# A change to a kernel

A Trainium2 kernel in raw Bass. Each change is traced through the code before it is run; then its result is given, and at the end why.

## The inputs

From the reference program:

~~~python
kernel_name = 'mk_dlrm_tower_d1_rec_r8_8a80e6'
~~~

The reference program's inputs, by name, type and shape:

~~~text
r_bottom_output: float32 [2048, 128]
ids: int32 [2048, 26]
tbl_0: float32 [12500, 128]
tbl_1: float32 [125000, 128]
tbl_2: float32 [1250, 128]
tbl_3: float32 [12500, 128]
tbl_4: float32 [1250, 128]
tbl_5: float32 [12500, 128]
tbl_6: float32 [12500, 128]
tbl_7: float32 [1250, 128]
tbl_8: float32 [1250, 128]
tbl_9: float32 [1000, 128]
tbl_10: float32 [12500, 128]
tbl_11: float32 [12500, 128]
tbl_12: float32 [1250, 128]
tbl_13: float32 [1250, 128]
tbl_14: float32 [12500, 128]
tbl_15: float32 [1250, 128]
tbl_16: float32 [12500, 128]
tbl_17: float32 [1250, 128]
tbl_18: float32 [1250, 128]
tbl_19: float32 [1250, 128]
tbl_20: float32 [1250, 128]
tbl_21: float32 [1000, 128]
tbl_22: float32 [1000, 128]
tbl_23: float32 [1250, 128]
tbl_24: float32 [1000, 128]
tbl_25: float32 [1250, 128]
W_top1: float32 [479, 512]
b_top1: float32 [512]
W_top2: float32 [512, 256]
b_top2: float32 [256]
W_top3: float32 [256, 1]
~~~

## The kernel

This version passes the check below.

~~~python
import concourse.bass as bass
from concourse import mybir
from contextlib import ExitStack
import numpy as np
P = 128
BATCH = 2048
TABLES = 26
NF = TABLES + 1
TABLE_ROWS = [12500, 125000, 1250, 12500, 1250, 12500, 12500, 1250, 1250, 1000, 12500, 12500, 1250, 1250,
              12500, 1250, 12500, 1250, 1250, 1250, 1250, 1000, 1000, 1250, 1000, 1250]
H1, H2 = 512, 256
NT = BATCH // P
Q = 4
G = P // Q
FP = 32
HP = 125
HOT = [9, 2, 21, 4, 22, 7, 8, 24, 12, 13]
ODD_A, ODD_B = [2, 4, 8, 12], [2, 6, 10]
EVEN_A, EVEN_B = [0, 3, 7, 11, 14], [0, 2, 5, 9, 13]
STARTS = [ODD_A, ODD_A, ODD_B, ODD_B, EVEN_A, EVEN_A, EVEN_A, [0, 2, 6, 10, 14], EVEN_B, EVEN_B]
NHOT = len(HOT)
CUT = [TABLE_ROWS[t] // HP for t in HOT]
COLD = [t for t in range(TABLES) if t not in HOT]
NCOLD = len(COLD)
ORDER = [t + 1 for t in COLD] + [t + 1 for t in HOT] + [0]
BOT = NF - 1
GROUP = 4
NGROUP = NCOLD // GROUP
RING = 4
EXTRA = {0: 1, 1: 1, 14: 1, 15: 1}
GATHERS = [(t, g) for t in range(NT) for g in range(NGROUP + EXTRA.get(t, 0))]
ROWS_RING = 10
LOADED = [8, 9, 7, 4, 5, 6, 0, 1, 2, 3]
RAW_AT = ["E0", "E1", "E2", "W2", "GR", "HT", "W2", "W1", "H1", "W1"]
def blocks():
    out = []
    for n in range(NHOT):
        picked = [t for t in range(NT) if GROUP * EXTRA.get(t, 0) <= n]
        for s, e in zip(STARTS[n], STARTS[n][1:] + [NT]):
            tiles = sorted([t for t in picked if s <= t < e], key=lambda t: t % RING)
            out.append((n, s, tiles))
        assert sorted(t for b in out if b[0] == n for t in b[2]) == picked
    return out
FIRST = [(n, s, tiles) for n, s, tiles in blocks() if s == 0]
FIRST.sort(key=lambda b: LOADED.index(b[0]))
LATER = sorted([b for b in blocks() if b[1] > 0], key=lambda b: (b[1], LOADED.index(b[0])))
PICKS = FIRST + LATER
NPICK = len(PICKS)
FIRST_PICK = [next(p for p, b in enumerate(PICKS) if b[0] == n) for n in LOADED]
assert FIRST_PICK == sorted(FIRST_PICK)
CHUNKS = [[2 * c, 2 * c + 1] for c in range(7)] + [[14], [15]]
CHUNK_OF = {t: c for c, tiles in enumerate(CHUNKS) for t in tiles}
CN = 2 * P
LAST = len(CHUNKS) - 1
SHIFTS = 14
KI = NF // 3
K = KI * SHIFTS
def w1_rows():
    row = {}
    for i in range(NF):
        for j in range(i + 1, NF):
            row[(i, j)] = len(row)
    parts = [[-1] * P for _ in range(3)]
    for i in range(NF):
        for shift in range(1, SHIFTS + 1):
            a, b = (i, i + shift) if i + shift < NF else (i + 1, i + shift - NF)
            if a < NF and (i + shift < NF or shift < SHIFTS):
                parts[i // KI][i % KI * SHIFTS + shift - 1] = row[tuple(sorted((ORDER[a], ORDER[b])))]
    assert sorted(r for part in parts for r in part if r >= 0) == list(range(len(row)))
    return parts + [[len(row) + d for d in range(P)]]
def part(c):
    at = P if c == LAST else 0
    return (c - 1 if c == LAST else c) % 2, slice(at, at + P * len(CHUNKS[c]))
def columns_of(c):
    return [P * t + G * q + g for q in range(Q) for t in CHUNKS[c] for g in range(G)]
def dlrm_tower(nc, bottom, ids, hot_ids, tables, w1, b1, w2, b2, w3, scratch, out):
    F32 = mybir.dt.float32
    F32R = mybir.dt.float32r
    I32 = mybir.dt.int32
    U32 = mybir.dt.uint32
    ALU = mybir.AluOpType
    ACT = mybir.ActivationFunctionType
    with ExitStack() as ctx:
        def sb(name, shape, dt=F32):
            return ctx.enter_context(nc.sbuf_tensor(name, shape, dt))
        def psum(name, shape):
            return ctx.enter_context(nc.psum_tensor(name, shape, F32))
        def sem(name):
            return ctx.enter_context(nc.semaphore(name))
        idx_all = sb("idx_all", [P, len(GATHERS), GROUP], U32)
        rows = sb("rows", [P, ROWS_RING, GROUP, P])
        hot_hi = [sb(f"hot_hi_{n}", [HP, CUT[n], P], F32R) for n in range(NHOT)]
        hot_lo = [sb(f"hot_lo_{n}", [HP, CUT[n], P], F32R) for n in range(NHOT)]
        hot_idf = sb("hot_idf", [P, RING * P], F32R)
        onehot = sb("onehot", [HP, 3, 4, RING * P], F32R)
        rowid = {c: sb(f"rowid_{c}", [HP, c]) for c in sorted(set(CUT))}
        hotT = sb("hotT", [P, NHOT, RING * P + 4])
        embT = sb("embT", [P, P, FP])
        botT = sb("botT", [P, 2, CN])
        gram = sb("gram", [P, NF, 2 * G])
        zT = sb("zT", [P, 3, CN])
        h1T = sb("h1T", [P, H1 // P, CN])
        h2T = sb("h2T", [P, H2 // P, CN])
        ysb = sb("ysb", [P, 2, 2 * G])
        w1_sb = sb("w1_sb", [P, 4, H1])
        w2_sb = sb("w2_sb", [P, H1 // P, H2])
        w3_sb = sb("w3_sb", [P, H2 // P])
        b1_sb = sb("b1_sb", [P, H1 // P])
        b2_sb = sb("b2_sb", [P, H2 // P])
        ident = sb("ident", [P, P])
        identR = sb("identR", [P, P], F32R)
        emb_flat = embT[0:HP, :, :].rearrange("p b f -> p (b f)")
        RAW = {"E0": emb_flat[:, 0:1280], "E1": emb_flat[:, 1280:2560], "E2": emb_flat[:, 2560:3840],
               "W1": w1_sb[0:HP, :, :].rearrange("p c n -> p (c n)"),
               "W2": w2_sb[0:HP, :, :].rearrange("p c n -> p (c n)"),
               "H1": h1T[0:HP, :, :].rearrange("p c n -> p (c n)"),
               "GR": gram[0:HP, :, :].rearrange("p j g -> p (j g)"),
               "HT": hotT[0:HP, 0:GROUP, :].rearrange("p n b -> p (n b)")}
        raw = [RAW[RAW_AT[k]][:, 0:CUT[n] * P] for k, n in enumerate(LOADED)]
        hot_int = zT[0:NPICK, 0:2, :].rearrange("p c n -> p (c n)").bitcast(I32)
        featP = psum("featP", [P, 3, 512])
        idsP = psum("idsP", [P, 2, 512])
        workP = psum("workP", [P, 3, 512])
        ids_in = sem("ids_in")
        hot_ids_in = sem("hot_ids_in")
        table_in = [sem(f"table_in_{s}") for s in sorted(set(RAW_AT))]
        bottom_in = [sem(f"bottom_in_{b}") for b in range(2)]
        weights_in = sem("weights_in")
        ident_zero = sem("ident_zero")
        ident_ready = sem("ident_ready")
        rowid_ready = sem("rowid_ready")
        idf_zero = sem("idf_zero")
        consts_ready = sem("consts_ready")
        hi_ready = sem("hi_ready")
        hi_shown = sem("hi_shown")
        lo_ready = sem("lo_ready")
        rows_in = [sem(f"rows_in_{s}") for s in range(ROWS_RING)]
        spread_done = sem("spread_done")
        onehot_ready = sem("onehot_ready")
        onehot_used = sem("onehot_used")
        feat_full = sem("feat_full")
        feat_free = sem("feat_free")
        emb_staged = sem("emb_staged")
        work_full = sem("work_full")
        work_act = sem("work_act")
        work_dve = sem("work_dve")
        gram_out = sem("gram_out")
        z_in = [sem(f"z_in_{b}") for b in range(2)]
        y_stored = [sem(f"y_stored_{b}") for b in range(2)]
        def tower_steps(t):
            steps = []
            for c, tiles in enumerate(CHUNKS[:LAST - 2]):
                if t == tiles[-1] + 1:
                    steps += [("hidden1", c, 0)]
                if t == tiles[-1] + 2:
                    steps += [("hidden1", c, 1)] + ([("hidden2", c, 0), ("y", c, 0)] if c < LAST - 3 else [])
            return steps
        def turns(t):
            return [("turn", t, g) for g in range(NGROUP + EXTRA.get(t, 0))]
        def picks_from(t):
            return [("pick", p, 0) for p in range(NPICK) if PICKS[p][1] == t]
        def window(t):
            picks = [x for x in picks_from(t + 1) if t != 1 or x not in picks_from(2)[:2]]
            tower = tower_steps(t)
            late = [x for x in tower if x[0] == "y"]
            tower = [x for x in tower if x[0] != "y"]
            steps = []
            if t % 2 == 0:
                steps = picks + tower
            else:
                while picks or tower:
                    steps += picks[:1] + tower[:1]
                    picks, tower = picks[1:], tower[1:]
            steps, middle = steps[:-1], steps[-1:]
            rows = turns(t)
            if len(steps) == 2:
                return rows[:2] + steps[:1] + rows[2:] + steps[1:] + [("gram", t, 0)] + middle + [("gram", t, 1)] + late
            mixed = []
            while len(rows) > 2:
                mixed += rows[:1] + steps[:1]
                rows, steps = rows[1:], steps[1:]
            return mixed + rows + steps + [("gram", t, 0)] + middle + [("gram", t, 1)] + late
        def first_window():
            picks, rows = picks_from(0), turns(0)
            steps = []
            for k, x in enumerate(picks):
                steps += [x] + (rows[k // 2:k // 2 + 1] if k % 2 == 1 else [])
            first, second = picks_from(2)[:2]
            return steps + rows[len(picks) // 2:] + [("gram", 0, 0), first, ("gram", 0, 1), second]
        def last_windows():
            c = LAST - 3
            rows = turns(NT - 2)
            steps = rows[:2] + [("hidden2", c, 0)] + rows[2:] + [("gram", NT - 2, 0), ("y", c, 0), ("gram", NT - 2, 1)]
            rows = turns(NT - 1)
            steps += rows[:3] + [("hidden1", c + 1, 0)] + rows[3:] + [("hidden1", c + 1, 1)]
            steps += [("gram", NT - 1, 0), ("gram", NT - 1, 1)]
            steps += [("hidden2", c + 1, 0), ("hidden1", c + 2, 0), ("y", c + 1, 0), ("hidden1", c + 2, 1),
                      ("hidden2", c + 2, 0), ("y", c + 2, 0)]
            return steps + [("hidden1", LAST, 0), ("hidden1", LAST, 1), ("hidden2", LAST, 0), ("y", LAST, 0)]
        STEPS = first_window() + [x for t in range(1, NT - 2) for x in window(t)] + last_windows()
        STAGE_AFTER = {t: max([STEPS.index(("gram", t - 1, 1))] + [STEPS.index(("pick", p, 0)) for p in range(NPICK)
                                                                   if PICKS[p][1] <= t and t in PICKS[p][2]])
                       for t in range(1, NT)}
        FEAT = {x: k for k, x in enumerate(x for x in STEPS if x[0] in ("pick", "turn"))}
        WORK = {x: k for k, x in enumerate(x for x in STEPS if x[0] in ("gram", "hidden1", "hidden2", "y"))}
        ON_DVE = [x for x in WORK if x[0] == "hidden2" or x[0] in ("gram", "hidden1") and x[2] == 1
                  or x == ("hidden1", LAST - 2, 0)]
        ON_ACT = [x for x in WORK if x not in ON_DVE]
        PARTS = [[(0, 4), (4, 8)] if CUT[b[0]] == 8 else [(0, 4), (4, 7), (7, 10)] for b in PICKS]
        CHUNK = [(p, k) for p in range(NPICK) for k in range(len(PARTS[p]))]
        def feat_at(step):
            return FEAT[step] % 3
        def work_at(step):
            return WORK[step] % 3
        def wait_work_copied(eng, step):
            if step in ON_DVE:
                eng.wait_ge(work_dve, ON_DVE.index(step) + 1)
            else:
                eng.wait_ge(work_act, ON_ACT.index(step) + 1)
        block = ctx.enter_context(nc.Block())
        def write_products(eng, c, strips):
            n = G * len(CHUNKS[c])
            lines = scratch[c % 2, 0:(NF + 1) * NF * Q * n].rearrange("(i j q g) -> q i j g", j=NF, q=Q, g=n)
            for q in strips:
                eng.dma_start(lines[q], gram[32 * q:32 * q + NF + 1, :, 0:n]).then_inc(gram_out, 16)
        def read_pairs(eng, c, parts):
            n = G * len(CHUNKS[c])
            eng.wait_ge(gram_out, 16 * Q * (c + 1))
            for kt in parts:
                at = (kt * KI * (NF + 1) + 1) * Q * n
                src = scratch[c % 2, at:at + KI * (NF + 1) * Q * n].rearrange("(i s x) -> i s x", i=KI, x=Q * n)
                eng.dma_start(zT[0:K, kt, part(c)[1]], src[:, 0:SHIFTS, :]).then_inc(z_in[c % 2], 16)
        @block.sync
        def _(sp):
            sp.dma_start(idx_all[:], ids).then_inc(ids_in, 16)
            sp.dma_start(hot_int, hot_ids).then_inc(hot_ids_in, 16)
            def load_bottom(c):
                at = P * CHUNKS[c][0]
                sp.dma_start(botT[:, c % 2, :], bottom[:, at:at + CN]).then_inc(bottom_in[c % 2], 16)
            def load_table(k):
                n = LOADED[k]
                src = tables[HOT[n]].rearrange("(p c) d -> p (c d)", p=HP)
                for a, b in ((0, 112), (112, HP)):
                    sp.dma_start(raw[k][a:b, :], src[a:b, :]).then_inc(
                        table_in[sorted(set(RAW_AT)).index(RAW_AT[k])], 16)
            for k in range(NHOT):
                if RAW_AT[k] in RAW_AT[:k]:
                    sp.wait_ge(lo_ready, max(i for i in range(k) if RAW_AT[i] == RAW_AT[k]) + 1)
                load_table(k)
                if k == 4:
                    load_bottom(0)
            load_bottom(1)
            sp.wait_ge(lo_ready, NHOT)
            sp.dma_start(w1_sb[:], w1.rearrange("(c p) n -> p c n", p=P)).then_inc(weights_in, 16)
            sp.dma_start(w2_sb[:], w2.rearrange("(c p) n -> p c n", p=P)).then_inc(weights_in, 16)
            for dst, src in ((w3_sb, w3), (b1_sb, b1), (b2_sb, b2)):
                sp.dma_start(dst[:], src).then_inc(weights_in, 16)
            def regroup(c):
                shared = c == LAST
                for u in range(2):
                    wait_work_copied(sp, ("gram", CHUNKS[c][-1], u))
                write_products(sp, c, range(2) if shared else range(Q))
                if c > 0:
                    sp.wait_ge(work_full, WORK[("hidden1", c - 2 if shared else c - 1, 1)] + 1)
                read_pairs(sp, c, range(2) if shared else range(3))
            def store(c):
                n, at = len(CHUNKS[c]), P * CHUNKS[c][0]
                wait_work_copied(sp, ("y", c, 0))
                sp.dma_start(out[0:1, at:at + n * P].rearrange("o (r q g) -> (o q) r g", r=n, q=Q),
                             ysb[0:97:32, c % 2, 0:n * G].rearrange("q (r g) -> q r g", r=n)).then_inc(y_stored[c % 2], 16)
            for step in STEPS:
                kind, x, y = step
                if kind == "gram" and y == 1 and x == CHUNKS[CHUNK_OF[x]][-1]:
                    regroup(CHUNK_OF[x])
                elif kind == "hidden1" and y == 1 and x + 2 < LAST:
                    sp.wait_ge(work_full, WORK[step] + 1)
                    load_bottom(x + 2)
                elif kind == "y":
                    store(x)
            for b in range(2):
                sp.wait_ge(y_stored[b], 16 * len(CHUNKS[b::2]))
        @block.gpsimd
        def _(pool):
            nc.gpsimd.memset(ident[:], 0.0).then_inc(ident_zero, 1)
            pool.wait_ge(ident_zero, 1)
            nc.gpsimd.affine_select(out=ident[:], in_=ident[:], compare_op=ALU.not_equal, fill=1.0, base=0,
                                    pattern=[[-1, P]], channel_multiplier=1).then_inc(ident_ready, 1)
            for c in rowid:
                nc.gpsimd.iota(rowid[c][:], [[1, c]], base=0, channel_multiplier=c,
                               allow_small_or_imprecise_dtypes=True).then_inc(rowid_ready, 1)
            pool.wait_ge(ids_in, 16)
            for k, (t, g) in enumerate(GATHERS):
                slot = k % ROWS_RING
                if k >= ROWS_RING:
                    before = GATHERS[k - ROWS_RING]
                    pool.wait_ge(feat_full, FEAT[("turn", before[0], before[1])] + 1)
                for m in range(GROUP):
                    nc.gpsimd.indirect_dma_start(
                        rows[:, slot, m, :], None, tables[(COLD + HOT)[GROUP * g + m]],
                        bass.IndirectOffsetOnAxis(ap=idx_all[:, k, m:m + 1], axis=0),
                    ).then_inc(rows_in[slot], 16)
        def copy(eng, dst, src):
            return nc.vector.tensor_copy(dst, src) if eng is nc.vector else nc.scalar.copy(dst, src)
        def wait_onehot_used(eng, j):
            p, k = CHUNK[j]
            if k == len(PARTS[p]) - 1:
                eng.wait_ge(feat_full, FEAT[("pick", p, 0)] + 1)
            else:
                eng.wait_ge(onehot_used, sum(1 for a, b in CHUNK[:j + 1] if b < len(PARTS[a]) - 1))
        def copy_work(eng, step):
            kind, x, y = step
            b = work_at(step)
            if kind == "gram":
                at = G * CHUNKS[CHUNK_OF[x]].index(x) + (G // 2) * y
                return copy(eng, gram[:, :, at:at + G // 2],
                            workP[:, b, 0:(G // 2) * NF].rearrange("p (g j) -> p j g", j=NF))
            n = len(CHUNKS[x]) * P
            if kind == "y":
                return copy(eng, ysb[:, x % 2, 0:n // Q], workP[:, b, 0:n // Q])
            for k in range(2):
                o = 2 * y + k
                dst = (h1T if kind == "hidden1" else h2T)[:, o, 0:n]
                bias = (b1_sb if kind == "hidden1" else b2_sb)[:, o:o + 1]
                src = workP[:, b, k * CN:k * CN + n]
                if eng is nc.vector:
                    op = nc.vector.tensor_scalar(dst, src, bias, 0.0, ALU.add, ALU.max)
                else:
                    op = nc.scalar.activation(dst, src, ACT.Relu, bias=bias)
            return op
        def wait_before_copy(eng, step):
            kind, x, y = step
            eng.wait_ge(work_full, WORK[step] + 1)
            if kind == "gram":
                c = CHUNK_OF[x]
                if x == CHUNKS[c][0] and c > 0:
                    eng.wait_ge(gram_out, 16 * Q * c)
            elif kind == "y":
                if x >= 2:
                    eng.wait_ge(y_stored[x % 2], 16 * (x // 2))
            else:
                eng.wait_ge(weights_in, 16 * 5)
        @block.vector
        def _(dve):
            nc.vector.memset(hot_idf[:].bitcast(F32), 0.0).then_inc(idf_zero, 1)
            dve.wait_ge(ident_ready, 1)
            nc.vector.tensor_copy(identR[:], ident[:]).then_inc(consts_ready, 1)
            dve.wait_ge(hot_ids_in, 16)
            dve.wait_ge(idf_zero, 1)
            nc.vector.tensor_copy(hot_idf[0:NPICK, :], hot_int).then_inc(consts_ready, 1)
            dve.wait_ge(rowid_ready, len(rowid))
            def make_onehot(p):
                n, _, tiles = PICKS[p]
                cols = len(tiles) * P
                dve.wait_ge(spread_done, p + 1)
                for k, (lo, hi) in enumerate(PARTS[p]):
                    j = CHUNK.index((p, k))
                    if j >= 3:
                        wait_onehot_used(dve, j - 3)
                    nc.vector.tensor_tensor(
                        onehot[:, j % 3, 0:hi - lo, 0:cols],
                        idsP[0:HP, p % 2, 0:cols].unsqueeze(1).to_broadcast([HP, hi - lo, cols]),
                        rowid[CUT[n]][:, lo:hi].unsqueeze(2).to_broadcast([HP, hi - lo, cols]),
                        ALU.is_equal).then_inc(onehot_ready, 1)
            def make_lo(k):
                n = LOADED[k]
                if k < len(FIRST):
                    dve.wait_ge(hi_shown, k + 1)
                    hi = workP[0:HP, :, :].rearrange("p b n -> p (b n)")[:, 0:CUT[n] * P]
                else:
                    dve.wait_ge(hi_ready, k + 1)
                    hi = hot_hi[n][:].bitcast(F32).rearrange("p c d -> p (c d)")
                nc.vector.tensor_tensor(hot_lo[n][:].rearrange("p c d -> p (c d)"), raw[k], hi,
                                        ALU.subtract).then_inc(lo_ready, 1)
                if k == 2:
                    dve.wait_ge(lo_ready, 3)
                    nc.vector.memset(embT[:, :, NF:FP], 0.0).then_inc(consts_ready, 1)
            make_onehot(0)
            make_lo(0)
            for step in STEPS:
                kind, x, y = step
                if kind == "pick" and x + 1 in FIRST_PICK:
                    make_lo(FIRST_PICK.index(x + 1))
                if kind == "pick" and x + 1 < NPICK:
                    make_onehot(x + 1)
                elif step in ON_DVE:
                    wait_before_copy(dve, step)
                    copy_work(nc.vector, step).then_inc(work_dve, 1)
        @block.scalar
        def _(act):
            def make_hi(k):
                n = LOADED[k]
                s = sorted(set(RAW_AT)).index(RAW_AT[k])
                act.wait_ge(table_in[s], 32 * RAW_AT[:k + 1].count(RAW_AT[k]))
                nc.scalar.copy(hot_hi[n][:].rearrange("p c d -> p (c d)"), raw[k]).then_inc(hi_ready, 1)
                if k >= len(FIRST):
                    return
                act.wait_ge(hi_ready, k + 1)
                if k > 0:
                    act.wait_ge(lo_ready, k)
                nc.scalar.copy(workP[0:HP, :, :].rearrange("p b n -> p (b n)")[:, 0:CUT[n] * P],
                               hot_hi[n][:].bitcast(F32).rearrange("p c d -> p (c d)")).then_inc(hi_shown, 1)
            def copy_pick(p):
                n, begin, tiles = PICKS[p]
                step = ("pick", p, 0)
                if max(tiles) >= RING:
                    act.wait_ge(emb_staged, max(tiles) - RING + 1)
                act.wait_ge(feat_full, FEAT[step] + 1)
                a = 0
                while a < len(tiles):
                    b = a + 1
                    while b < len(tiles) and tiles[b] % RING == tiles[b - 1] % RING + 1:
                        b += 1
                    at = tiles[a] % RING * P
                    op = nc.scalar.copy(hotT[:, n, at:at + (b - a) * P], featP[:, feat_at(step), a * P:b * P])
                    a = b
                op.then_inc(feat_free, 1)
            def copy_turn(t, g):
                step = ("turn", t, g)
                act.wait_ge(feat_full, FEAT[step] + 1)
                nc.scalar.copy(embT[:, :, GROUP * g:GROUP * (g + 1)],
                               featP[:, feat_at(step), :].rearrange("p (f b) -> p b f", f=GROUP)
                               ).then_inc(feat_free, 1)
            def stage(t):
                c = CHUNK_OF[t]
                m = len(CHUNKS[c])
                act.wait_ge(feat_free, 1 + max(FEAT[("pick", p, 0)] for p in range(NPICK) if t in PICKS[p][2]))
                half, cols = part(c)
                act.wait_ge(bottom_in[half], 16 * ((c - (c == LAST)) // 2 + 1))
                if t > 0:
                    act.wait_ge(work_full, WORK[("gram", t - 1, 1)] + 1)
                at = t % RING * P
                for a in range(GROUP * EXTRA.get(t, 0), NHOT, GROUP):
                    b = min(a + GROUP, NHOT)
                    nc.scalar.copy(embT[:, :, NCOLD + a:NCOLD + b],
                                   hotT[:, a:b, at:at + P].rearrange("p f b -> p b f"))
                nc.scalar.copy(embT[:, :, BOT].rearrange("p (q g) -> p q g", q=Q),
                               botT[:, half, cols].rearrange("p (q r g) -> p q r g", q=Q, r=m)
                               [:, :, CHUNKS[c].index(t), :]).then_inc(emb_staged, 1)
            for k in range(2):
                make_hi(k)
            for step in STEPS:
                kind, x, y = step
                if kind == "pick":
                    if x + 2 in FIRST_PICK:
                        make_hi(FIRST_PICK.index(x + 2))
                    copy_pick(x)
                elif kind == "turn":
                    if x == y == 0:
                        act.wait_ge(lo_ready, 3)
                    copy_turn(x, y)
                elif step in ON_ACT:
                    wait_before_copy(act, step)
                    copy_work(nc.scalar, step).then_inc(work_act, 1)
                for t in range(1, NT):
                    if STEPS.index(step) == STAGE_AFTER[t]:
                        stage(t)
                if step == ("gram", NT - 1, 1):
                    for u in range(2):
                        wait_work_copied(act, ("gram", NT - 1, u))
                    write_products(act, LAST, range(2, Q))
                    act.wait_ge(work_full, WORK[("hidden1", LAST - 2, 1)] + 1)
                    read_pairs(act, LAST, range(2, 3))
                if step == ("pick", len(FIRST) - 1, 0):
                    stage(0)
        @block.tensor
        def _(pe):
            pe.wait_ge(ident_ready, 1)
            pe.wait_ge(consts_ready, 2)
            def spread_ids(p):
                if p >= 2:
                    pe.wait_ge(onehot_ready, sum(len(PARTS[a]) for a in range(p - 1)))
                cols = len(PICKS[p][2]) * P
                nc.tensor.matmul(idsP[:, p % 2, 0:cols], identR[:, p:p + 1].to_broadcast([P, P]),
                                 hot_idf[:, 0:cols],
                                 start=True, stop=True).then_inc(spread_done, 1)
            def wait_feat_free(step):
                if FEAT[step] >= 3:
                    pe.wait_ge(feat_free, FEAT[step] - 2)
            def wait_work_free(step):
                if WORK[step] >= 3:
                    for before, k in WORK.items():
                        if k == WORK[step] - 3:
                            wait_work_copied(pe, before)
            def pick(p):
                n, _, tiles = PICKS[p]
                step = ("pick", p, 0)
                wait_feat_free(step)
                if p in FIRST_PICK:
                    pe.wait_ge(lo_ready, LOADED.index(n) + 1)
                acc = featP[:, feat_at(step), 0:len(tiles) * P]
                for k, (lo, hi) in enumerate(PARTS[p]):
                    j = CHUNK.index((p, k))
                    pe.wait_ge(onehot_ready, j + 1)
                    for c in range(lo, hi):
                        columns = onehot[:, j % 3, c - lo, 0:len(tiles) * P]
                        nc.tensor.matmul(acc, hot_hi[n][:, c, :], columns, start=c == 0, stop=False)
                        last = nc.tensor.matmul(acc, hot_lo[n][:, c, :], columns, start=False, stop=c == CUT[n] - 1)
                        if c == CUT[n] - 1:
                            last.then_inc(feat_full, 1)
                        elif c == hi - 1:
                            last.then_inc(onehot_used, 1)
                if p + 2 < NPICK:
                    spread_ids(p + 2)
            def turn(t, g):
                step = ("turn", t, g)
                wait_feat_free(step)
                k = GATHERS.index((t, g))
                pe.wait_ge(rows_in[k % ROWS_RING], 16 * GROUP * (k // ROWS_RING + 1))
                for m in range(GROUP):
                    last = nc.tensor.transpose(featP[:, feat_at(step), m * P:(m + 1) * P],
                                               rows[:, k % ROWS_RING, m, :], ident[:])
                last.then_inc(feat_full, 1)
            def gram_unit(t, u):
                step = ("gram", t, u)
                wait_work_free(step)
                if u == 0:
                    if t == 0:
                        pe.wait_ge(consts_ready, 3)
                        pe.wait_ge(lo_ready, len(FIRST))
                    pe.wait_ge(feat_free, FEAT[("turn", t, NGROUP + EXTRA.get(t, 0) - 1)] + 1)
                    pe.wait_ge(emb_staged, t + 1)
                for m in range(G // 2):
                    for q in range(Q):
                        b = G * q + (G // 2) * u + m
                        last = nc.tensor.matmul(workP[32 * q:32 * q + 32, work_at(step), m * NF:(m + 1) * NF],
                                                embT[:, b, :], embT[:, b, 0:NF], start=True, stop=True)
                    if m == G // 2 - 1:
                        last.then_inc(work_full, 1)
            def hidden1(c, y):
                step = ("hidden1", c, y)
                n = len(CHUNKS[c]) * P
                half, cols = part(c)
                wait_work_free(step)
                if y == 0:
                    pe.wait_ge(weights_in, 16 * 5)
                    pe.wait_ge(bottom_in[half], 16 * ((c - (c == LAST)) // 2 + 1))
                for k in range(2):
                    col = slice((2 * y + k) * P, (2 * y + k + 1) * P)
                    acc = workP[:, work_at(step), k * CN:k * CN + n]
                    nc.tensor.matmul(acc, w1_sb[:, 3, col], botT[:, half, cols], start=True, stop=False)
                    if y == k == 0:
                        pe.wait_ge(z_in[c % 2], 16 * 3 * (c // 2 + 1))
                    for kt in range(3):
                        last = nc.tensor.matmul(acc, w1_sb[0:K, kt, col], zT[0:K, kt, cols],
                                                start=False, stop=kt == 2)
                        if k == 1 and kt == 2:
                            last.then_inc(work_full, 1)
            def hidden2(c):
                step = ("hidden2", c, 0)
                n = len(CHUNKS[c]) * P
                wait_work_free(step)
                wait_work_copied(pe, ("hidden1", c, 0))
                wait_work_copied(pe, ("hidden1", c, 1))
                for o in range(H2 // P):
                    acc = workP[:, work_at(step), o * CN:o * CN + n]
                    for k in range(H1 // P):
                        last = nc.tensor.matmul(acc, w2_sb[:, k, o * P:(o + 1) * P], h1T[:, k, 0:n],
                                                start=k == 0, stop=k == H1 // P - 1)
                        if o == H2 // P - 1 and k == H1 // P - 1:
                            last.then_inc(work_full, 1)
            def result(c):
                step = ("y", c, 0)
                m = len(CHUNKS[c]) * P // Q
                wait_work_free(step)
                wait_work_copied(pe, ("hidden2", c, 0))
                for q in range(Q):
                    for o in range(H2 // P):
                        last = nc.tensor.matmul(workP[32 * q:32 * q + 32, work_at(step), 0:m],
                                                w3_sb[:, o:o + 1].to_broadcast([P, 32]),
                                                h2T[:, o, q * m:(q + 1) * m], start=o == 0, stop=o == 1)
                last.then_inc(work_full, 1)
            for p in range(2):
                spread_ids(p)
            for step in STEPS:
                kind, x, y = step
                if kind == "pick":
                    pick(x)
                elif kind == "turn":
                    turn(x, y)
                elif kind == "gram":
                    gram_unit(x, y)
                elif kind == "hidden1":
                    hidden1(x, y)
                elif kind == "hidden2":
                    hidden2(x)
                else:
                    result(x)
def kernel(**inputs):
    import concourse.bacc as _bacc
    from concourse import mybir as _mybir
    from concourse.bass_utils import run_bass_kernel_spmd as _run
    nc = _bacc.Bacc("TRN2", target_bir_lowering=False, num_devices=1)
    arrays = {}
    def dram(name, a):
        a = np.ascontiguousarray(a)
        arrays[name] = a
        return nc.dram_tensor(name, a.shape, _mybir.dt.from_np(a.dtype), kind="ExternalInput").ap()
    def columns(name):
        return np.asarray(inputs[name]).reshape(-1, P).T
    w1 = np.asarray(inputs["W_top1"])
    zero = np.zeros((1, H1), w1.dtype)
    w1 = np.concatenate([w1[r:r + 1] if r >= 0 else zero for part in w1_rows() for r in part])
    all_ids = np.asarray(inputs["ids"])
    hot_ids = np.zeros((NPICK, RING * P), np.int32)
    for p, (n, _, tiles) in enumerate(PICKS):
        hot_ids[p, :P * len(tiles)] = np.concatenate([all_ids[P * t:P * (t + 1), HOT[n]] for t in tiles])
    gathered = np.stack([all_ids[P * t:P * (t + 1), [(COLD + HOT)[GROUP * g + m] for m in range(GROUP)]]
                         for t, g in GATHERS], axis=1)
    order = [b for c in range(len(CHUNKS)) for b in columns_of(c)]
    bottom = dram("bottom", np.asarray(inputs["r_bottom_output"])[order].T)
    ids = dram("ids", np.ascontiguousarray(gathered).view(np.uint32))
    hot = dram("hot_ids", hot_ids)
    tables = [dram(f"table_{t}", inputs[f"tbl_{t}"]) for t in range(TABLES)]
    w = [dram("w1", w1), dram("b1", columns("b_top1")), dram("w2", inputs["W_top2"]),
         dram("b2", columns("b_top2")), dram("w3", columns("W_top3"))]
    out = nc.dram_tensor("y", (1, BATCH), _mybir.dt.float32, kind="ExternalOutput").ap()
    scratch = nc.dram_tensor("scratch", (2, (NF + 1) * (NF + 1) * 2 * P), _mybir.dt.float32, kind="Internal").ap()
    dlrm_tower(nc, bottom, ids, hot, tables, *w, scratch, out)
    r = _run(nc, [arrays], core_ids=[0])
    return r.results[0]["y"].reshape(BATCH, 1)
~~~

## The check

Each version is built for the chip and then run in the instruction-level simulator with its race detector on. The run must end, and the outputs must be finite and agree with the reference within bounds. A version can fail by a data race, a semaphore race, a deadlock, NaN or inf, wrong values, a read of memory that it has not written, or a refusal by the build. The simulator fills memory that was never written with NaN and refuses most reads of bytes that still belong to an earlier tile.

## Change 1, to the kernel above

~~~diff
--- before.py
+++ after.py
@@ -14,8 +14,8 @@
 G = P // Q
 FP = 32
 HP = 125
-HOT = [9, 2, 21, 4, 22, 7, 8, 24, 12, 13]
-ODD_A, ODD_B = [2, 4, 8, 12], [2, 6, 10]
+HOT = [2, 4, 7, 8, 9, 21, 22, 24, 12, 13]
+ODD_A, ODD_B = [2, 6, 10], [2, 4, 8, 12]
 EVEN_A, EVEN_B = [0, 3, 7, 11, 14], [0, 2, 5, 9, 13]
 STARTS = [ODD_A, ODD_A, ODD_B, ODD_B, EVEN_A, EVEN_A, EVEN_A, [0, 2, 6, 10, 14], EVEN_B, EVEN_B]
 NHOT = len(HOT)
@@ -27,15 +27,19 @@
 GROUP = 4
 NGROUP = NCOLD // GROUP
 RING = 4
-EXTRA = {0: 1, 1: 1, 14: 1, 15: 1}
-GATHERS = [(t, g) for t in range(NT) for g in range(NGROUP + EXTRA.get(t, 0))]
+EXTRA = {0: 4, 1: 4, 14: 2, 15: 2}
+GATHERS = [(t, g) for t in range(NT) for g in range(NGROUP + (t in EXTRA))]
+WIDTH = [GROUP if g < NGROUP else EXTRA[t] for t, g in GATHERS]
 ROWS_RING = 10
-LOADED = [8, 9, 7, 4, 5, 6, 0, 1, 2, 3]
-RAW_AT = ["E0", "E1", "E2", "W2", "GR", "HT", "W2", "W1", "H1", "W1"]
+EARLY = 8
+SHOWN = 2
+AHEAD = [6, 7, 8]
+LOADED = [8, 9, 7, 4, 5, 6, 2, 3, 0, 1]
+RAW_AT = ["E0", "E1", "E2", "HD", "GR", "HT", "WA", "WB", "HD", "WA"]
 def blocks():
     out = []
     for n in range(NHOT):
-        picked = [t for t in range(NT) if GROUP * EXTRA.get(t, 0) <= n]
+        picked = [t for t in range(NT) if EXTRA.get(t, 0) <= n]
         for s, e in zip(STARTS[n], STARTS[n][1:] + [NT]):
             tiles = sorted([t for t in picked if s <= t < e], key=lambda t: t % RING)
             out.append((n, s, tiles))
@@ -46,6 +50,7 @@
 LATER = sorted([b for b in blocks() if b[1] > 0], key=lambda b: (b[1], LOADED.index(b[0])))
 PICKS = FIRST + LATER
 NPICK = len(PICKS)
+NFIRST = len(FIRST)
 FIRST_PICK = [next(p for p, b in enumerate(PICKS) if b[0] == n) for n in LOADED]
 assert FIRST_PICK == sorted(FIRST_PICK)
 CHUNKS = [[2 * c, 2 * c + 1] for c in range(7)] + [[14], [15]]
@@ -99,11 +104,12 @@
         botT = sb("botT", [P, 2, CN])
         gram = sb("gram", [P, NF, 2 * G])
         zT = sb("zT", [P, 3, CN])
-        h1T = sb("h1T", [P, H1 // P, CN])
-        h2T = sb("h2T", [P, H2 // P, CN])
+        hidden = sb("hidden", [P, (H1 + H2) // P, CN])
+        h1T, h2T = hidden[:, 0:H1 // P, :], hidden[:, H1 // P:, :]
         ysb = sb("ysb", [P, 2, 2 * G])
-        w1_sb = sb("w1_sb", [P, 4, H1])
-        w2_sb = sb("w2_sb", [P, H1 // P, H2])
+        weights = sb("weights", [P, 4 * H1 + H1 // P * H2])
+        w1_sb = weights[:, 0:4 * H1].rearrange("p (c n) -> p c n", n=H1)
+        w2_sb = weights[:, 4 * H1:].rearrange("p (c n) -> p c n", n=H2)
         w3_sb = sb("w3_sb", [P, H2 // P])
         b1_sb = sb("b1_sb", [P, H1 // P])
         b2_sb = sb("b2_sb", [P, H2 // P])
@@ -111,18 +117,17 @@
         identR = sb("identR", [P, P], F32R)
         emb_flat = embT[0:HP, :, :].rearrange("p b f -> p (b f)")
         RAW = {"E0": emb_flat[:, 0:1280], "E1": emb_flat[:, 1280:2560], "E2": emb_flat[:, 2560:3840],
-               "W1": w1_sb[0:HP, :, :].rearrange("p c n -> p (c n)"),
-               "W2": w2_sb[0:HP, :, :].rearrange("p c n -> p (c n)"),
-               "H1": h1T[0:HP, :, :].rearrange("p c n -> p (c n)"),
+               "WA": weights[0:HP, 0:1280], "WB": weights[0:HP, 1280:2560],
+               "HD": hidden[0:HP, :, :].rearrange("p c n -> p (c n)"),
                "GR": gram[0:HP, :, :].rearrange("p j g -> p (j g)"),
                "HT": hotT[0:HP, 0:GROUP, :].rearrange("p n b -> p (n b)")}
         raw = [RAW[RAW_AT[k]][:, 0:CUT[n] * P] for k, n in enumerate(LOADED)]
-        hot_int = zT[0:NPICK, 0:2, :].rearrange("p c n -> p (c n)").bitcast(I32)
+        hot_int = zT[:, 0:2, :].rearrange("p c n -> p (c n)").bitcast(I32)
         featP = psum("featP", [P, 3, 512])
         idsP = psum("idsP", [P, 2, 512])
         workP = psum("workP", [P, 3, 512])
-        ids_in = sem("ids_in")
-        hot_ids_in = sem("hot_ids_in")
+        ids_in = [sem(f"ids_in_{b}") for b in range(2)]
+        hot_ids_in = [sem(f"hot_ids_in_{b}") for b in range(2)]
         table_in = [sem(f"table_in_{s}") for s in sorted(set(RAW_AT))]
         bottom_in = [sem(f"bottom_in_{b}") for b in range(2)]
         weights_in = sem("weights_in")
@@ -156,7 +161,7 @@
                     steps += [("hidden1", c, 1)] + ([("hidden2", c, 0), ("y", c, 0)] if c < LAST - 3 else [])
             return steps
         def turns(t):
-            return [("turn", t, g) for g in range(NGROUP + EXTRA.get(t, 0))]
+            return [("turn", t, g) for g in range(NGROUP + (t in EXTRA))]
         def picks_from(t):
             return [("pick", p, 0) for p in range(NPICK) if PICKS[p][1] == t]
         def window(t):
@@ -182,11 +187,11 @@
             return mixed + rows + steps + [("gram", t, 0)] + middle + [("gram", t, 1)] + late
         def first_window():
             picks, rows = picks_from(0), turns(0)
-            steps = []
-            for k, x in enumerate(picks):
-                steps += [x] + (rows[k // 2:k // 2 + 1] if k % 2 == 1 else [])
             first, second = picks_from(2)[:2]
-            return steps + rows[len(picks) // 2:] + [("gram", 0, 0), first, ("gram", 0, 1), second]
+            steps = picks[:1]
+            for k in range(len(rows) - 1):
+                steps += [picks[k + 1], rows[k]]
+            return steps + rows[-1:] + picks[NFIRST - 1:] + [("gram", 0, 0), first, ("gram", 0, 1), second]
         def last_windows():
             c = LAST - 3
             rows = turns(NT - 2)
@@ -203,6 +208,7 @@
                        for t in range(1, NT)}
         FEAT = {x: k for k, x in enumerate(x for x in STEPS if x[0] in ("pick", "turn"))}
         WORK = {x: k for k, x in enumerate(x for x in STEPS if x[0] in ("gram", "hidden1", "hidden2", "y"))}
+        HI_AFTER = [("pick", NFIRST - 3, 0), ("turn", 0, NGROUP), ("pick", NFIRST - 1, 0)]
         ON_DVE = [x for x in WORK if x[0] == "hidden2" or x[0] in ("gram", "hidden1") and x[2] == 1
                   or x == ("hidden1", LAST - 2, 0)]
         ON_ACT = [x for x in WORK if x not in ON_DVE]
@@ -232,8 +238,8 @@
                 eng.dma_start(zT[0:K, kt, part(c)[1]], src[:, 0:SHIFTS, :]).then_inc(z_in[c % 2], 16)
         @block.sync
         def _(sp):
-            sp.dma_start(idx_all[:], ids).then_inc(ids_in, 16)
-            sp.dma_start(hot_int, hot_ids).then_inc(hot_ids_in, 16)
+            sp.dma_start(idx_all[:, 0:EARLY, :], ids[:, 0:EARLY, :]).then_inc(ids_in[0], 16)
+            sp.dma_start(hot_int[0:NFIRST, :], hot_ids[0:NFIRST, :]).then_inc(hot_ids_in[0], 16)
             def load_bottom(c):
                 at = P * CHUNKS[c][0]
                 sp.dma_start(botT[:, c % 2, :], bottom[:, at:at + CN]).then_inc(bottom_in[c % 2], 16)
@@ -247,12 +253,15 @@
                 if RAW_AT[k] in RAW_AT[:k]:
                     sp.wait_ge(lo_ready, max(i for i in range(k) if RAW_AT[i] == RAW_AT[k]) + 1)
                 load_table(k)
+                if k == 1:
+                    sp.dma_start(idx_all[:, EARLY:, :], ids[:, EARLY:, :]).then_inc(ids_in[1], 16)
+                    sp.dma_start(hot_int[64:64 + NPICK - NFIRST, :], hot_ids[NFIRST:, :]).then_inc(hot_ids_in[1], 16)
                 if k == 4:
                     load_bottom(0)
             load_bottom(1)
             sp.wait_ge(lo_ready, NHOT)
-            sp.dma_start(w1_sb[:], w1.rearrange("(c p) n -> p c n", p=P)).then_inc(weights_in, 16)
-            sp.dma_start(w2_sb[:], w2.rearrange("(c p) n -> p c n", p=P)).then_inc(weights_in, 16)
+            sp.dma_start(w1_sb, w1.rearrange("(c p) n -> p c n", p=P)).then_inc(weights_in, 16)
+            sp.dma_start(w2_sb, w2.rearrange("(c p) n -> p c n", p=P)).then_inc(weights_in, 16)
             for dst, src in ((w3_sb, w3), (b1_sb, b1), (b2_sb, b2)):
                 sp.dma_start(dst[:], src).then_inc(weights_in, 16)
             def regroup(c):
@@ -288,13 +297,15 @@
             for c in rowid:
                 nc.gpsimd.iota(rowid[c][:], [[1, c]], base=0, channel_multiplier=c,
                                allow_small_or_imprecise_dtypes=True).then_inc(rowid_ready, 1)
-            pool.wait_ge(ids_in, 16)
+            pool.wait_ge(ids_in[0], 16)
             for k, (t, g) in enumerate(GATHERS):
                 slot = k % ROWS_RING
+                if k == EARLY:
+                    pool.wait_ge(ids_in[1], 16)
                 if k >= ROWS_RING:
                     before = GATHERS[k - ROWS_RING]
                     pool.wait_ge(feat_full, FEAT[("turn", before[0], before[1])] + 1)
-                for m in range(GROUP):
+                for m in range(WIDTH[k]):
                     nc.gpsimd.indirect_dma_start(
                         rows[:, slot, m, :], None, tables[(COLD + HOT)[GROUP * g + m]],
                         bass.IndirectOffsetOnAxis(ap=idx_all[:, k, m:m + 1], axis=0),
@@ -344,9 +355,9 @@
             nc.vector.memset(hot_idf[:].bitcast(F32), 0.0).then_inc(idf_zero, 1)
             dve.wait_ge(ident_ready, 1)
             nc.vector.tensor_copy(identR[:], ident[:]).then_inc(consts_ready, 1)
-            dve.wait_ge(hot_ids_in, 16)
+            dve.wait_ge(hot_ids_in[0], 16)
             dve.wait_ge(idf_zero, 1)
-            nc.vector.tensor_copy(hot_idf[0:NPICK, :], hot_int).then_inc(consts_ready, 1)
+            nc.vector.tensor_copy(hot_idf[0:NFIRST, :], hot_int[0:NFIRST, :]).then_inc(consts_ready, 1)
             dve.wait_ge(rowid_ready, len(rowid))
             def make_onehot(p):
                 n, _, tiles = PICKS[p]
@@ -363,14 +374,18 @@
                         ALU.is_equal).then_inc(onehot_ready, 1)
             def make_lo(k):
                 n = LOADED[k]
-                if k < len(FIRST):
-                    dve.wait_ge(hi_shown, k + 1)
+                if SHOWN <= k < NFIRST:
+                    dve.wait_ge(hi_shown, k + 1 - SHOWN)
                     hi = workP[0:HP, :, :].rearrange("p b n -> p (b n)")[:, 0:CUT[n] * P]
                 else:
                     dve.wait_ge(hi_ready, k + 1)
                     hi = hot_hi[n][:].bitcast(F32).rearrange("p c d -> p (c d)")
                 nc.vector.tensor_tensor(hot_lo[n][:].rearrange("p c d -> p (c d)"), raw[k], hi,
                                         ALU.subtract).then_inc(lo_ready, 1)
+                if k == 1:
+                    dve.wait_ge(hot_ids_in[1], 16)
+                    later = slice(64, 64 + NPICK - NFIRST)
+                    nc.vector.tensor_copy(hot_idf[later, :], hot_int[later, :]).then_inc(consts_ready, 1)
                 if k == 2:
                     dve.wait_ge(lo_ready, 3)
                     nc.vector.memset(embT[:, :, NF:FP], 0.0).then_inc(consts_ready, 1)
@@ -378,10 +393,13 @@
             make_lo(0)
             for step in STEPS:
                 kind, x, y = step
-                if kind == "pick" and x + 1 in FIRST_PICK:
+                if kind == "pick" and x + 1 in FIRST_PICK and FIRST_PICK.index(x + 1) not in AHEAD:
                     make_lo(FIRST_PICK.index(x + 1))
                 if kind == "pick" and x + 1 < NPICK:
                     make_onehot(x + 1)
+                    if x + 1 == NFIRST:
+                        for k in AHEAD:
+                            make_lo(k)
                 elif step in ON_DVE:
                     wait_before_copy(dve, step)
                     copy_work(nc.vector, step).then_inc(work_dve, 1)
@@ -392,10 +410,10 @@
                 s = sorted(set(RAW_AT)).index(RAW_AT[k])
                 act.wait_ge(table_in[s], 32 * RAW_AT[:k + 1].count(RAW_AT[k]))
                 nc.scalar.copy(hot_hi[n][:].rearrange("p c d -> p (c d)"), raw[k]).then_inc(hi_ready, 1)
-                if k >= len(FIRST):
+                if not SHOWN <= k < NFIRST:
                     return
                 act.wait_ge(hi_ready, k + 1)
-                if k > 0:
+                if k > SHOWN:
                     act.wait_ge(lo_ready, k)
                 nc.scalar.copy(workP[0:HP, :, :].rearrange("p b n -> p (b n)")[:, 0:CUT[n] * P],
                                hot_hi[n][:].bitcast(F32).rearrange("p c d -> p (c d)")).then_inc(hi_shown, 1)
@@ -417,31 +435,41 @@
             def copy_turn(t, g):
                 step = ("turn", t, g)
                 act.wait_ge(feat_full, FEAT[step] + 1)
-                nc.scalar.copy(embT[:, :, GROUP * g:GROUP * (g + 1)],
-                               featP[:, feat_at(step), :].rearrange("p (f b) -> p b f", f=GROUP)
+                w = WIDTH[GATHERS.index((t, g))]
+                nc.scalar.copy(embT[:, :, GROUP * g:GROUP * g + w],
+                               featP[:, feat_at(step), 0:w * P].rearrange("p (f b) -> p b f", f=w)
                                ).then_inc(feat_free, 1)
-            def stage(t):
+            def stage_picked(t, a, b):
+                picked = [("pick", p, 0) for p in range(NPICK) if t in PICKS[p][2] and a <= PICKS[p][0] < b]
+                act.wait_ge(feat_free, 1 + max(FEAT[x] for x in picked))
+                at = t % RING * P
+                return nc.scalar.copy(embT[:, :, NCOLD + a:NCOLD + b],
+                                      hotT[:, a:b, at:at + P].rearrange("p f b -> p b f"))
+            def stage_bottom(t):
                 c = CHUNK_OF[t]
                 m = len(CHUNKS[c])
-                act.wait_ge(feat_free, 1 + max(FEAT[("pick", p, 0)] for p in range(NPICK) if t in PICKS[p][2]))
                 half, cols = part(c)
                 act.wait_ge(bottom_in[half], 16 * ((c - (c == LAST)) // 2 + 1))
                 if t > 0:
                     act.wait_ge(work_full, WORK[("gram", t - 1, 1)] + 1)
-                at = t % RING * P
-                for a in range(GROUP * EXTRA.get(t, 0), NHOT, GROUP):
-                    b = min(a + GROUP, NHOT)
-                    nc.scalar.copy(embT[:, :, NCOLD + a:NCOLD + b],
-                                   hotT[:, a:b, at:at + P].rearrange("p f b -> p b f"))
-                nc.scalar.copy(embT[:, :, BOT].rearrange("p (q g) -> p q g", q=Q),
-                               botT[:, half, cols].rearrange("p (q r g) -> p q r g", q=Q, r=m)
-                               [:, :, CHUNKS[c].index(t), :]).then_inc(emb_staged, 1)
+                return nc.scalar.copy(embT[:, :, BOT].rearrange("p (q g) -> p q g", q=Q),
+                                      botT[:, half, cols].rearrange("p (q r g) -> p q r g", q=Q, r=m)
+                                      [:, :, CHUNKS[c].index(t), :])
+            def stage(t):
+                if t == 0:
+                    stage_picked(0, 4, 8).then_inc(emb_staged, 1)
+                    return
+                stage_bottom(t)
+                first = EXTRA.get(t, 0)
+                for a in range(first, NHOT, GROUP):
+                    last = stage_picked(t, a, min(a + GROUP, NHOT))
+                last.then_inc(emb_staged, 1)
             for k in range(2):
                 make_hi(k)
             for step in STEPS:
                 kind, x, y = step
                 if kind == "pick":
-                    if x + 2 in FIRST_PICK:
+                    if x + 2 in FIRST_PICK and FIRST_PICK.index(x + 2) not in AHEAD:
                         make_hi(FIRST_PICK.index(x + 2))
                     copy_pick(x)
                 elif kind == "turn":
@@ -460,8 +488,14 @@
                     write_products(act, LAST, range(2, Q))
                     act.wait_ge(work_full, WORK[("hidden1", LAST - 2, 1)] + 1)
                     read_pairs(act, LAST, range(2, 3))
-                if step == ("pick", len(FIRST) - 1, 0):
+                if step == ("pick", NFIRST - 2, 0):
+                    act.wait_ge(lo_ready, 3)
+                    stage_picked(0, 8, NHOT)
+                    stage_bottom(0)
+                if step == ("pick", NFIRST - 1, 0):
                     stage(0)
+                if step in HI_AFTER:
+                    make_hi(AHEAD[HI_AFTER.index(step)])
         @block.tensor
         def _(pe):
             pe.wait_ge(ident_ready, 1)
@@ -470,7 +504,10 @@
                 if p >= 2:
                     pe.wait_ge(onehot_ready, sum(len(PARTS[a]) for a in range(p - 1)))
                 cols = len(PICKS[p][2]) * P
-                nc.tensor.matmul(idsP[:, p % 2, 0:cols], identR[:, p:p + 1].to_broadcast([P, P]),
+                if p == NFIRST:
+                    pe.wait_ge(consts_ready, 3)
+                at = p if p < NFIRST else 64 + p - NFIRST
+                nc.tensor.matmul(idsP[:, p % 2, 0:cols], identR[:, at:at + 1].to_broadcast([P, P]),
                                  hot_idf[:, 0:cols],
                                  start=True, stop=True).then_inc(spread_done, 1)
             def wait_feat_free(step):
@@ -505,8 +542,8 @@
                 step = ("turn", t, g)
                 wait_feat_free(step)
                 k = GATHERS.index((t, g))
-                pe.wait_ge(rows_in[k % ROWS_RING], 16 * GROUP * (k // ROWS_RING + 1))
-                for m in range(GROUP):
+                pe.wait_ge(rows_in[k % ROWS_RING], 16 * sum(WIDTH[k % ROWS_RING:k + 1:ROWS_RING]))
+                for m in range(WIDTH[k]):
                     last = nc.tensor.transpose(featP[:, feat_at(step), m * P:(m + 1) * P],
                                                rows[:, k % ROWS_RING, m, :], ident[:])
                 last.then_inc(feat_full, 1)
@@ -515,9 +552,9 @@
                 wait_work_free(step)
                 if u == 0:
                     if t == 0:
-                        pe.wait_ge(consts_ready, 3)
-                        pe.wait_ge(lo_ready, len(FIRST))
-                    pe.wait_ge(feat_free, FEAT[("turn", t, NGROUP + EXTRA.get(t, 0) - 1)] + 1)
+                        pe.wait_ge(consts_ready, 4)
+                        pe.wait_ge(lo_ready, NFIRST)
+                    pe.wait_ge(feat_free, FEAT[turns(t)[-1]] + 1)
                     pe.wait_ge(emb_staged, t + 1)
                 for m in range(G // 2):
                     for q in range(Q):
~~~

### Trace

1. The diff, hunk by hunk.
- `HOT`, `STARTS`, `EXTRA`, `WIDTH` and `LOADED` change the table order, pick blocks and width of the extra gather. `RAW_AT` moves the raw staging areas.
- `hidden` and `weights` each merge two SBUF buffers. `hot_int` spans all of zT's partitions.
- `ids_in` and `hot_ids_in` become two semaphores each.
- `first_window` interleaves picks and turns differently, and `HI_AFTER` is new.
- SP splits both id loads. Pool waits at `k == EARLY`.
- DVE converts ids in two copies: rows 0:6 of `hot_idf`, then rows from 64 on inside `make_lo(1)`. It runs `AHEAD` lows early.
- ACT splits `stage` in parts. `hi_shown` counts from k = 2.
- PE uses row `at` of identR, waits for `consts_ready` 3 at p == NFIRST, and counts widths in `rows_in`.

2. Table sizes and blocks. CUT becomes 10,10,10,10,8,8,8,8,10,10. With `ODD_A = [2, 6, 10]`, n = 0 and 1 pick tiles 2..13 in three blocks of four. n = 2 and 3 pick 2..15 in blocks [2,3], [4..7], [8..11], [12..15]. FIRST holds n = 8,9,7,4,5,6, so NFIRST = 6. The total is 3+3+4+4+6*5 = 44 = NPICK. FIRST_PICK = [0..5, 9, 10, 11, 12], which is sorted. No block exceeds four tiles, and the ring columns t % 4 are distinct.

3. Extra gathers. Tiles 0 and 1 gather n = 0..3 with width 4, into embT columns 16:20. Tiles 14 and 15 gather two, into columns 16:18. `stage(14)` copies a = 2..6 and 6..10, columns 18:26. Tile 0 gets 20:24 and 24:26 from picks and 26 from the bottom. All 27 columns have a writer. The semaphore total `16 * sum(WIDTH[k % 10:k + 1:10])` equals what the gathers in that slot increment, so these counts close.

4. Staging areas. WA and WB are 1280 columns each of `weights` (3072 columns). HD has 1536, GR 1728, HT 2064. Raw k = 8 reuses HD after `lo_ready` 4, and k = 9 reuses WA after `lo_ready` 7. The HT area is hotT[0:4], and picks of n < 4 start at p = 9, after PE has waited for `lo_ready` >= 7 there. Weights load after `lo_ready` 10. Nothing overlaps unordered here.

5. Does the new first window deadlock? STEPS begins p0, p1, turn0, p2, turn1, p3, turn2, p4, turn3, turn4, p5, gram. ACT runs hi 0, 1, then at p0 hi 2, then at p1 hi 3, which waits for `lo_ready` 3. DVE reaches lo 2 at p1 with `hi_shown` >= 1 from hi 2. turn0 waits for `lo_ready` 3, the same event. hi 6, 7, 8 come after p3, turn4 and p5. DVE's lows 6..8 come after `make_onehot(6)`, whose spread PE issues after pick 4, with `consts_ready` 3 produced in `make_lo(1)`. No cycle appears.

6. workP as scratch. k = 2 is the first user, and k = 3..5 wait for the previous low before overwriting. gram(0,0) waits for `lo_ready` >= 6. Lows 6 and later read `hot_hi`. This is ordered.

7. Tile 0 staging. `stage_picked(0, 8, 10)` and `stage_bottom(0)` run after p4 with `lo_ready` 3 reached. They carry no increment, but the later copy for 4..8 on ACT carries `emb_staged`. The Trainium skill calls ScalarE's queue strict FIFO, so the later increment covers them. The memset of columns 27:32 is covered by `consts_ready` 4.

8. The late id copy. DVE executes `nc.vector.tensor_copy(hot_idf[later, :], hot_int[later, :])` with `later` = 64:102 and all 512 columns, inside `make_lo(1)`. PE's `spread_ids` reads `hot_idf[:, 0:cols]`, all 128 partitions, as the moving operand. For p < 6, column `at` = p of identR has zeros in rows 64:102, so values are unaffected, yet those bytes are still read. Question: is every early read ordered with the write?

9. Order for spread 0. DVE runs `make_onehot(0)` first, which waits for `spread_done` >= 1, so that read precedes the copy.

10. Order for spread 1. PE issues it in `for p in range(2)` right after spread 0, having waited only for `ident_ready` and `consts_ready` 2. Its completion makes `spread_done` 2. DVE's stream before the copy is `make_onehot(0)`, `make_lo(0)`, then at step p0 `make_lo(1)`: waits `hi_ready` 2 and `hot_ids_in[1]` 16. Neither depends on PE: `hi_ready` comes from ACT after a table load, and the id load comes from SP after k = 1 without a PE wait. `spread_done` >= 2 is waited for only in `make_onehot(1)`, which follows `make_lo(1)`. So spread 1's read of columns 0:384, partitions 64:102, has no ordering with the write.

11. Order for spread 2. PE issues it after pick(0), which waits for `lo_ready` 1 and `onehot_ready` 3; the spread itself waits for `onehot_ready` 3. All of these precede the copy on DVE, so PE is not behind it. DVE waits for `spread_done` 3 only in `make_onehot(2)`, and its `consts_ready` increment to 3 is waited for by PE only `if p == NFIRST`. The same write and this read are unordered in both directions. Pick(0) is some 20 matmuls against one DVE subtraction and a DMA wait, so real overlap is plausible too. Spread 3 follows pick(1), whose one-hots DVE makes after the copy, so it is ordered.

12. Does the earlier arrangement hide this? Before, one copy filled rows 0:NPICK before `consts_ready` 2, so PE never read while DVE wrote. The split removed that cover for rows 64:102 while the matmul kept its full partition range.

13. Remaining checks. Start partition 64 with 38 rows is a legal quadrant start. zT rows 64:102 are written by SP's second DMA before the DVE copy. Rows 6..63 of `hot_idf` hold memset zeros, so no unwritten bytes are read. The merged buffers keep the same total size.

14. Forecast. Values, counts and progress appear sound. The fault met first is the `hot_idf` write in `make_lo(1)` against the full-height reads of spreads 1 and 2, unordered on every schedule, which a race detector should report. The doubt is whether the detector sees an overlap whose values are multiplied by zero; the bytes are shared all the same.

Verdict before the run: it fails with a data race (chance of passing: 14 in 100).

### Result

The version failed with a data race.

~~~text
RaceCondition: Single-core race (core 0)
WRITE(hot_idf) without proper synchronization with prior op READ(hot_idf) which is PE instruction #2, but this WRITE is only synchronized with PE instructions through #1.
Prior Instruction I-2044 :  PE Matmult out=[dt.float32@idsP_set+512:[[1024, 128], [1, 256]]] in=[dt.float32r@hot_idf_set:[[512, 128], [1, 256]], dt.float32r@identR_set+1:[[128, 128], [0, 128]]] start_tensor_calc=True stop_tensor_calc=True tile_size=(128, 128) tile_position=(0, 0)  update:S[spread_done]++1
Current Instruction I-1104 : DVE TensorCopy wait:S[hot_ids_in_1]>=16 out=[dt.float32r@hot_idf_set+32768:[[512, 38], [1, 512]]] in=[dt.int32@zT_set+49152:[[768, 38], [1, 512]]]  update:S[consts_ready]++1
~~~

## Trying a fix

Steps 10 and 11 found it. PE instruction #2 is spread 1, reading all 128 partitions and 256 columns of `hot_idf`; I-1104 writes 38 rows from partition 64. The copy must also follow spread 2, so DVE has to wait for `spread_done` 3.

~~~diff
--- before.py
+++ after.py
@@ -385,4 +385,5 @@
                 if k == 1:
                     dve.wait_ge(hot_ids_in[1], 16)
+                    dve.wait_ge(spread_done, 3)
                     later = slice(64, 64 + NPICK - NFIRST)
                     nc.vector.tensor_copy(hot_idf[later, :], hot_int[later, :]).then_inc(consts_ready, 1)
~~~

The wait puts spreads 0 to 2 before the copy; spread 3 needs the one-hots of pick 1, which DVE makes after it. No cycle: spread 2 needs only `lo_ready` 1 and `onehot_ready` 3, both produced earlier on DVE. The added wait can hold DVE behind pick 0. The main remaining risk is a second fault in the new staging or window order that this race hid. Chance of passing: 85 in 100.

The patched version passed the check.

The pass confirms that DVE's wait for `spread_done` 3 orders the copy and brings no deadlock; the patched version was not run on a chip. It cures the fault for spreads 1 and 2. It gives up the overlap of the copy and `make_onehot(1)` with pick 0. Narrowing the early reads in `spread_ids` below partition 64 is another place to mend. "needs only" omits `ident_ready` 1 and `consts_ready` 2; no cycle follows.

## Why change 1 failed

The deciding rule, from the message, is that a write and another engine's read of overlapping bytes need an ordering, even when zero weights discard their values. In the kernel before the change, one copy filled `hot_idf[0:NPICK, :]` before `consts_ready` 2.

On a chip (not run), the code points to unchanged results: columns `at` = 1 and 2 of identR are zero in rows 64 to 101, and old zeros or new ids are both finite. The Trainium skill's architecture overview calls unsynced concurrent access a real hazard in general, so the harmlessness rests on these zeros.

The trace in hindsight. The forecast was right. Step 10 decided it, with step 9 showing why synchronization stops at PE instruction #1. One detail of step 10 is false: "columns 0:384". Pick 1 is n = 9 with `EVEN_B` starting 0, 2, so its tiles are 0 and 1 and the read is 256 columns, as the message prints. Step 1's "row `at` of identR" is false too: the code slices the column, `identR[:, at:at + 1]`, as step 8 says. The result settles step 14's doubt: the checker counts shared bytes even where the weights are zero. Step 11's second unordered read, spread 2 against the same copy, is not named by the message; the patched version orders it too, since the copy waits for `spread_done` 3.

To carry over. When one fill of a buffer is split into an early and a late copy, compare the late copy's bytes with the full operand range of each access that does not itself wait for that copy, including rows that meet zero weights, and find the wait that orders the two.
